# A change to a kernel

A Trainium2 kernel in Tile for eight cores. Each change is traced through the code before it is run; then its result is given, and at the end why.

## The inputs

From the reference program:

~~~python
kernel_name = 'mk_sandwich_d1_jaxref_r4_4d6cee'
~~~

The reference program's inputs, by name, type and shape, before any split over the cores:

~~~text
L0_attn_x: bfloat16 [8, 512, 256]
L0_attn_norm_w: bfloat16 [256]
L0_attn_norm_b: bfloat16 [256]
L0_attn_in_w: bfloat16 [1024, 256]
L0_attn_in_b: bfloat16 [1024]
L0_attn_conv_w: bfloat16 [512, 1, 4]
L0_attn_conv_b: bfloat16 [512]
L0_attn_xproj_w: bfloat16 [33, 512]
L0_attn_A_log: bfloat16 [16]
L0_attn_D: bfloat16 [512]
L0_attn_out_w: bfloat16 [256, 512]
L0_attn_out_b: bfloat16 [256]
L0_ffn_n1_w: bfloat16 [256]
L0_ffn_n2_w: bfloat16 [256]
L0_ffn_wq: bfloat16 [256, 256]
L0_ffn_wk: bfloat16 [256, 256]
L0_ffn_wv: bfloat16 [256, 256]
L0_ffn_wo: bfloat16 [256, 256]
L0_ffn_qn_w: bfloat16 [16]
L0_ffn_kn_w: bfloat16 [16]
L0_ffn_gate_w: bfloat16 [4, 256]
L0_ffn_e0_up: bfloat16 [512, 256]
L0_ffn_e0_down: bfloat16 [256, 512]
L0_ffn_e1_w1: bfloat16 [512, 256]
L0_ffn_e1_w2: bfloat16 [512, 256]
L0_ffn_e1_down: bfloat16 [256, 512]
L0_ffn_e2_l1: bfloat16 [512, 256]
L0_ffn_e2_l2: bfloat16 [512, 512]
L0_ffn_e2_l3: bfloat16 [512, 512]
L0_ffn_e2_l4: bfloat16 [256, 512]
L0_ffn_e3_down: bfloat16 [256, 256]
L0_ffn_e3_up: bfloat16 [512, 256]
L0_ffn_e3_out: bfloat16 [256, 512]
~~~

## The kernel

This version passes the check below.

~~~python
import concourse.bass as bass
import concourse.tile as tile
from concourse import mybir
from concourse.replica_groups import get_cc_xor_peer_info
ACT = mybir.ActivationFunctionType
ALU = mybir.AluOpType
F32 = mybir.dt.float32
F16 = mybir.dt.float16
BF16 = mybir.dt.bfloat16
AX = mybir.AxisListType
LN_EPS = 1e-5
RMS_EPS = 1.1920929e-07
FMAX = 3.0e38
def input_shard_spec():
    return {"L0_attn_x": (("core_a", "core_b", "hbm"), None, None)}
def kernel(tc, ins, outs):
    nc = tc.nc
    out = outs[0]
    v, s, g, pe, sp = nc.vector, nc.scalar, nc.gpsimd, nc.tensor, nc.sync
    I = {k.replace("L0_attn_", "a_").replace("L0_ffn_", "f_"): t[:] for k, t in ins.items()}
    from contextlib import ExitStack
    with ExitStack() as es:
        cst = es.enter_context(tc.sbuf_pool(name="cst", bufs=1))
        wk = es.enter_context(tc.sbuf_pool(name="wk", bufs=2))
        big = es.enter_context(tc.psum_pool(name="big", bufs=2))
        sm = es.enter_context(tc.psum_pool(name="sm", bufs=4))
        es.enter_context(tc.manual_schedule(engines={mybir.EngineType.Activation}))
        def C(shape, dt, name):
            return cst.tile(shape, dt, name=name)
        def W(shape, dt, name, bufs=2):
            return wk.tile(shape, dt, name=name, tag=name, bufs=bufs)
        def bigt(shape=(128, 4, 256)):
            return big.tile(list(shape), F32, name="bigp", tag="bigp")
        def smt(shape, dt=F32):
            return sm.tile(list(shape), dt, name="smp", tag="smp")
        def wload(key, name, O, nI, lo=0):
            t = C([128, nI, O], BF16, name)
            sp.dma_start_transpose(out=t[:], in_=I[key][lo:lo + O, :])
            return t
        s.preload_act_table(ACT.Silu)
        x_sb = C([128, 4, 256], BF16, "x_sb")
        xv = I["a_x"][0].rearrange("(t p) c -> p t c", p=128)
        sp.dma_start(out=x_sb[:, 0:2, :], in_=xv[:, 0:2, :])
        sp.dma_start(out=x_sb[:, 2:4, :], in_=xv[:, 2:4, :])
        in_wT = wload("a_in_w", "in_wT", 1024, 2)
        v1 = C([12, 128], BF16, "v1")
        v2 = C([12, 128], BF16, "v2")
        cw = C([4, 512], BF16, "cw")
        s.dma_start(out=v1[0:2, :], in_=I["a_norm_w"].rearrange("(n p) -> n p", p=128))
        s.dma_start(out=v1[2:4, :], in_=I["a_norm_b"].rearrange("(n p) -> n p", p=128))
        s.dma_start(out=v1[4:12, :], in_=I["a_in_b"].rearrange("(n p) -> n p", p=128))
        s.dma_start(out=cw[:], in_=I["a_conv_w"].rearrange("(n p) o k -> n (p o k)", p=128))
        s.dma_start(out=v2[0:4, :], in_=I["a_conv_b"].rearrange("(n p) -> n p", p=128))
        s.dma_start(out=v2[4:8, :], in_=I["a_D"].rearrange("(n p) -> n p", p=128))
        s.dma_start(out=v2[8:10, :], in_=I["f_n1_w"].rearrange("(n p) -> n p", p=128))
        s.dma_start(out=v2[10:12, :], in_=I["f_n2_w"].rearrange("(n p) -> n p", p=128))
        xp = C([16, 512], BF16, "xp")
        s.dma_start(out=xp[:], in_=I["a_xproj_w"][17:33, :])
        out_wT = wload("a_out_w", "out_wT", 256, 4)
        outb = C([1, 256], BF16, "outb")
        sp.dma_start(out=outb[:], in_=I["a_out_b"].unsqueeze(0))
        wqkv = C([128, 2, 768], BF16, "wqkv")
        for j, key in enumerate(("f_wq", "f_wk", "f_wv")):
            sp.dma_start_transpose(out=wqkv[:, :, 256 * j:256 * j + 256], in_=I[key])
        wrow = C([1, 2, 128], BF16, "wrow")
        sp.dma_start(out=wrow[:, 0, :].rearrange("o (a b) -> o a b", b=16), in_=I["f_qn_w"].unsqueeze(0).unsqueeze(0).broadcast_to([1, 8, 16]))
        sp.dma_start(out=wrow[:, 1, :].rearrange("o (a b) -> o a b", b=16), in_=I["f_kn_w"].unsqueeze(0).unsqueeze(0).broadcast_to([1, 8, 16]))
        woT = wload("f_wo", "woT", 192, 2, 64)
        gate = C([4, 256], BF16, "gate")
        sp.dma_start(out=gate[:], in_=I["f_gate_w"])
        w1T = wload("f_e1_w1", "w1T", 512, 2)
        w2T = wload("f_e1_w2", "w2T", 512, 2)
        l1T = wload("f_e2_l1", "l1T", 512, 2)
        e0uT = wload("f_e0_up", "e0uT", 512, 2)
        l2T = wload("f_e2_l2", "l2T", 512, 4)
        e3dnT = wload("f_e3_down", "e3dnT", 256, 2)
        l3T = wload("f_e2_l3", "l3T", 512, 4)
        e1dT = wload("f_e1_down", "e1dT", 192, 4, 64)
        e0dT = wload("f_e0_down", "e0dT", 192, 4, 64)
        e3uT = wload("f_e3_up", "e3uT", 512, 2)
        l4T = wload("f_e2_l4", "l4T", 192, 4, 64)
        e3oT = wload("f_e3_out", "e3oT", 192, 4, 64)
        zer = C([128, 512], BF16, "zer")
        g.memset(zer[:], 0.0)
        oneb = C([128, 128], BF16, "oneb")
        idb = C([128, 128], BF16, "idb")
        idh = C([128, 128], F16, "idh")
        g.memset(oneb[:], 1.0)
        for i_ in (idh, idb):
            g.affine_select(out=i_[:], in_=oneb[:], pattern=[[-1, 128]], compare_op=ALU.is_equal,
                            fill=0.0, base=0, channel_multiplier=1)
        def warm(n):
            ps = smt([128, 512])
            for _ in range(n):
                pe.matmul(ps[:], lhsT=zer[:, 0:128], rhs=zer[:], start=True, stop=True)
        warm(14)
        mh = C([128, 8], F32, "mh")
        g.memset(mh[:], -0.5)
        ee = C([128, 8], F32, "ee")
        g.memset(ee[:], 2.718281828459045)
        epsc = C([128, 1], F32, "epsc")
        g.memset(epsc[:], RMS_EPS)
        onesr = C([1, 128], BF16, "onesr")
        g.memset(onesr[:], 2.0)
        sixt = C([16, 128], BF16, "sixt")
        g.memset(sixt[:], 1.0 / 16)
        xiT = C([128, 4, 515], F16, "xiT")
        g.memset(xiT[:, :, 0:3], 0.0)
        vf = C([128, 24], F32, "vf")
        p = smt([128, 12], BF16)
        pe.transpose(out=p[:], in_=v1[:], identity=idb[0:12, 0:12])
        v.tensor_copy(out=vf[:, 0:12], in_=p[:])
        vg = C([128, 16], F32, "vg")
        p = smt([128, 28], BF16)
        cwv = cw[:].rearrange("n (p k) -> n p k", k=4)
        for k in range(4):
            pe.transpose(out=p[:, 12 + 4 * k:16 + 4 * k], in_=cwv[:, :, k], identity=idb[0:4, 0:4])
        pe.transpose(out=p[:, 0:12], in_=v2[:], identity=idb[0:12, 0:12])
        p_late = p
        OFF = {"norm_w": 0, "norm_b": 2, "in_b": 4, "conv_b": 12, "D": 16, "n1": 20, "n2": 22}
        def col(key, i):
            return vf[:, OFF[key] + i:OFF[key] + i + 1]
        dp1 = C([128, 4], F32, "dp1")
        dg = C([128, 4, 4, 128], F16, "dg")
        wc = C([128, 4, 128], F16, "wc")
        mw = C([128, 16], F32, "mw")
        gT = C([128, 2, 4], F16, "gT")
        va = C([128, 4, 16, 17], BF16, "va")
        def consts1():
            v.tensor_copy(out=vg[:], in_=p_late[:, 12:28])
            v.tensor_copy(out=vf[:, 12:24], in_=p_late[:, 0:12])
            for k in range(4):
                for n in range(4):
                    v.tensor_scalar(out=dg[:, k, n, :], in0=idh[:], scalar1=vg[:, 4 * k + n:4 * k + n + 1],
                                    scalar2=None, op0=ALU.mult)
            v.tensor_scalar(out=dp1[:], in0=vf[:, 16:20], scalar1=2.0, scalar2=1.0, op0=ALU.mult, op1=ALU.add)
        def consts2():
            ps = smt([128, 4, 128])
            for k in range(4):
                pe.matmul(ps[:, k, :], lhsT=xp[:, k * 128:(k + 1) * 128], rhs=sixt[:], start=True, stop=True)
            v.tensor_copy(out=wc[:], in_=ps[:])
        def consts3():
            wp = C([1, 128], F32, "wp")
            v.tensor_tensor(out=wp[:], in0=wrow[:, 0, :], in1=wrow[:, 1, :], op=ALU.mult)
            on1 = C([1, 16], F32, "on1")
            g.memset(on1[:], 1.0)
            ps = smt([128, 16])
            pe.matmul(ps[:], lhsT=wp[:], rhs=on1[:], start=True, stop=True)
            m1 = C([128, 2, 8], F32, "m1")
            m2 = C([128, 2, 8], F32, "m2")
            m3 = C([128, 2, 8], F32, "m3")
            g.memset(m1[:], 1.0)
            g.affine_select(out=m2[:], in_=m1[:], pattern=[[0, 2], [-16, 8]], compare_op=ALU.is_ge, fill=0.0,
                            base=0, channel_multiplier=1)
            g.affine_select(out=m3[:], in_=m2[:], pattern=[[0, 2], [16, 8]], compare_op=ALU.is_ge, fill=0.0,
                            base=15, channel_multiplier=-1)
            v.tensor_tensor(out=mw[:], in0=m3[:].rearrange("p a b -> p (a b)"), in1=ps[:], op=ALU.mult)
            g.memset(va[:, :, :, 16:17], 1.0)
        def consts4():
            pg = smt([128, 2, 4], BF16)
            for k in range(2):
                pe.transpose(out=pg[:, k, :], in_=gate[:, k * 128:(k + 1) * 128], identity=idb[0:4, 0:4])
            v.tensor_copy(out=gT[:], in_=pg[:])
        def pw(out_, in_, n):
            g.tensor_tensor(out=out_, in0=in_, in1=mh[:, 0:n], op=ALU.pow)
        rs1 = C([128, 4], F32, "rs1")
        vv = C([128, 4, 256], F16, "vv")
        xnT = C([128, 2, 512], F16, "xnT")
        def lnx(h):
            T = slice(2 * h, 2 * h + 2)
            N = slice(256 * h, 256 * h + 256)
            st = W([128, 2, 6], F32, "st")
            mv = W([128, 2, 2], F32, "mv")
            for t in range(2):
                v.bn_stats(out=st[:, t, :], in_=x_sb[:, 2 * h + t, :])
                v.bn_aggr(out=mv[:, t, :], in_=st[:, t, :])
            rr = W([128, 2, 2], F32, "rr")
            rv = W([128, 2], F32, "rv")
            v.tensor_scalar(out=rr[:, 1, :], in0=mv[:, :, 1], scalar1=1.0 + LN_EPS, scalar2=LN_EPS * LN_EPS,
                            op0=ALU.mult, op1=ALU.add)
            pw(rv[:], rr[:, 1, :], 2)
            v.tensor_scalar(out=rr[:, 0, :], in0=mv[:, :, 1], scalar1=LN_EPS, scalar2=0.25, op0=ALU.add, op1=ALU.mult)
            pw(rs1[:, T], rr[:, 0, :], 2)
            p = smt([128, 2, 2, 128], F16)
            for t in range(2):
                v.tensor_scalar(out=vv[:, 2 * h + t, :], in0=x_sb[:, 2 * h + t, :], scalar1=mv[:, t, 0:1],
                                scalar2=rv[:, t:t + 1], op0=ALU.subtract, op1=ALU.mult)
                for k in range(2):
                    pe.transpose(out=p[:, k, t, :], in_=vv[:, 2 * h + t, k * 128:(k + 1) * 128], identity=idh[:])
            for k in range(2):
                v.tensor_scalar(out=xnT[:, k, N], in0=p[:, k].rearrange("p a b -> p (a b)"),
                                scalar1=col("norm_w", k), scalar2=col("norm_b", k), op0=ALU.mult, op1=ALU.add)
        szT = C([128, 4, 512], F16, "szT")
        xcT = C([128, 4, 512], F16, "xcT")
        yT = C([128, 4, 512], F16, "yT")
        def inproj(h):
            N = slice(256 * h, 256 * h + 256)
            for half in range(2):
                ps = bigt()
                for m in range(4):
                    for k in range(2):
                        c0 = (4 * half + m) * 128
                        pe.matmul(ps[:, m, :], lhsT=in_wT[:, k, c0:c0 + 128], rhs=xnT[:, k, N], start=(k == 0), stop=(k == 1))
                    if half == 0:
                        v.tensor_scalar(out=xiT[:, m, 3 + 256 * h:259 + 256 * h], in0=ps[:, m, :], scalar1=col("in_b", m),
                                        scalar2=None, op0=ALU.add)
                    else:
                        s.activation(szT[:, m, N], ps[:, m, :], ACT.Silu, bias=col("in_b", 4 + m))
        def conv(h):
            N = slice(256 * h, 256 * h + 256)
            ps = bigt()
            for m in range(4):
                for k in range(4):
                    pe.matmul(ps[:, m, :], lhsT=dg[:, k, m, :], rhs=xiT[:, m, 256 * h + k:256 * h + k + 256],
                              start=(k == 0), stop=(k == 3))
                s.activation(xcT[:, m, N], ps[:, m, :], ACT.Silu, bias=col("conv_b", m))
        def gatey(h):
            N = slice(256 * h, 256 * h + 256)
            ps = smt([128, 256])
            for k in range(4):
                pe.matmul(ps[:], lhsT=wc[:, k, :], rhs=xcT[:, k, N], start=(k == 0), stop=(k == 3))
            th = W([128, 256], F16, "th")
            s.activation(th[:], ps[:], ACT.Tanh, scale=0.5)
            t1 = W([128, 4, 256], F16, "t1")
            for m in range(4):
                v.scalar_tensor_tensor(out=t1[:, m, :], in0=th[:], scalar=dp1[:, m:m + 1], in1=xcT[:, m, N],
                                       op0=ALU.add, op1=ALU.mult)
                v.tensor_tensor(out=yT[:, m, N], in0=t1[:, m, :], in1=szT[:, m, N], op=ALU.mult)
        x2 = C([128, 4, 256], F32, "x2")
        x3 = C([128, 4, 256], F32, "x3")
        cm = C([128, 4], F32, "cm")
        hT = C([128, 2, 512], F16, "hT")
        def outln(h):
            T = slice(2 * h, 2 * h + 2)
            r_sb = W([128, 2, 256], F32, "r_sb")
            st = W([128, 2, 6], F32, "st")
            mv = W([128, 2, 2], F32, "mv")
            ra = W([128, 2], F32, "ra")
            rsa = W([128, 2], F32, "rsa")
            for t in range(2):
                ps = smt([128, 256])
                tt = 2 * h + t
                for k in range(4):
                    pe.matmul(ps[:], lhsT=yT[:, k, tt * 128:(tt + 1) * 128], rhs=out_wT[:, k, :], start=(k == 0), stop=False)
                pe.matmul(ps[:], lhsT=onesr[:], rhs=outb[:], start=False, stop=True)
                v.scalar_tensor_tensor(out=r_sb[:, t, :], in0=x_sb[:, tt, :], scalar=rs1[:, tt:tt + 1], in1=ps[:],
                                       op0=ALU.mult, op1=ALU.add)
                v.bn_stats(out=st[:, t, :], in_=r_sb[:, t, :])
                v.bn_aggr(out=mv[:, t, :], in_=st[:, t, :])
            v.tensor_scalar(out=ra[:], in0=mv[:, :, 1], scalar1=4 * LN_EPS, scalar2=None, op0=ALU.add)
            pw(rsa[:], ra[:], 2)
            st3 = W([128, 2, 6], F32, "st3")
            mv3 = W([128, 2, 2], F32, "mv3")
            for t in range(2):
                tt = 2 * h + t
                v.scalar_tensor_tensor(out=x2[:, tt, :], in0=r_sb[:, t, :], scalar=rsa[:, t:t + 1], in1=x_sb[:, tt, :],
                                       op0=ALU.mult, op1=ALU.add)
                v.bn_stats(out=st3[:, t, :], in_=x2[:, tt, :])
                v.bn_aggr(out=mv3[:, t, :], in_=st3[:, t, :])
            rb = W([128, 2, 2], F32, "rb")
            rsb = W([128, 2, 2], F32, "rsb")
            v.tensor_scalar(out=rb[:, 1, :], in0=mv3[:, :, 1], scalar1=1.0 + RMS_EPS, scalar2=RMS_EPS * LN_EPS,
                            op0=ALU.mult, op1=ALU.add)
            pw(rsb[:, 1, :], rb[:, 1, :], 2)
            v.tensor_scalar(out=rb[:, 0, :], in0=mv3[:, :, 1], scalar1=LN_EPS, scalar2=None, op0=ALU.add)
            pw(rsb[:, 0, :], rb[:, 0, :], 2)
            hn = W([128, 2, 256], F16, "hn")
            p = smt([128, 2, 2, 128], F16)
            for t in range(2):
                tt = 2 * h + t
                v.tensor_scalar(out=hn[:, t, :], in0=x2[:, tt, :], scalar1=mv3[:, t, 0:1], scalar2=rsb[:, 1, t:t + 1],
                                op0=ALU.subtract, op1=ALU.mult)
                for k in range(2):
                    pe.transpose(out=p[:, k, t, :], in_=hn[:, t, k * 128:(k + 1) * 128], identity=idh[:])
            v.tensor_tensor(out=hT[:, :, 256 * h:256 * h + 256], in0=p[:].rearrange("p k a b -> p k (a b)"),
                            in1=vf[:, 20:22].unsqueeze(2).broadcast_to([128, 2, 256]), op=ALU.mult)
            nb = W([128, 2], F32, "nb")
            v.scalar_tensor_tensor(out=nb[:], in0=mv3[:, :, 0], scalar=-1.0, in1=rsb[:, 0, :], op0=ALU.mult, op1=ALU.mult)
            for t in range(2):
                s.activation(x3[:, 2 * h + t, :], x2[:, 2 * h + t, :], ACT.Identity, scale=rsb[:, 0, t:t + 1], bias=nb[:, t:t + 1])
            g.tensor_tensor(out=cm[:, T], in0=mv[:, :, 0], in1=rsa[:], op=ALU.mult)
        qT = C([128, 2, 512], F16, "qT")
        kTm = C([128, 16, 512], F16, "kTm")
        def qkv(h):
            N = slice(256 * h, 256 * h + 256)
            p = smt([128, 4, 2, 128], F16)
            for t in range(2):
                tt = 2 * h + t
                ps = bigt([128, 1024])
                for c0, w in ((0, 512), (512, 256)):
                    for k in range(2):
                        pe.matmul(ps[:, c0:c0 + w], lhsT=hT[:, k, tt * 128:(tt + 1) * 128], rhs=wqkv[:, k, c0:c0 + w],
                                  start=(k == 0), stop=(k == 1))
                sq = W([128, 512], F32, "sq")
                s.activation(sq[:], ps[:, 0:512], ACT.Square)
                ss = W([128, 32], F32, "ss")
                v.reduce_sum(out=ss[:], in_=sq[:].rearrange("p (a b) -> p a b", b=16), axis=AX.X)
                s.copy(out=va[:, tt, :, 0:16], in_=ps[:, 512:768].rearrange("p (h d) -> p h d", d=16))
                ln = W([128, 32], F32, "ln")
                s.activation(ln[:], ss[:], ACT.Ln, scale=1.0 / 16, bias=epsc[:])
                rs = W([128, 32], F32, "rs")
                s.activation(rs[:], ln[:], ACT.Exp, scale=-0.5)
                qk = W([128, 512], F16, "qk")
                v.tensor_tensor(out=qk[:].rearrange("p (a b) -> p a b", b=16), in0=ps[:, 0:512].rearrange("p (a b) -> p a b", b=16),
                                in1=rs[:].unsqueeze(2).broadcast_to([128, 32, 16]), op=ALU.mult)
                for b in range(4):
                    pe.transpose(out=p[:, b, t, :], in_=qk[:, b * 128:(b + 1) * 128], identity=idh[:])
            s.copy(out=qT[:, :, N], in_=p[:, 0:2].rearrange("p b t c -> p b (t c)"))
            kh = W([128, 2, 256], F16, "kh")
            v.tensor_copy(out=kh[:], in_=p[:, 2:4].rearrange("p b t c -> p b (t c)"))
            for hd in range(16):
                v.tensor_scalar(out=kTm[:, hd, N], in0=kh[:, hd // 8, :], scalar1=mw[:, hd:hd + 1], scalar2=None, op0=ALU.mult)
        def attn(h, av, heads_):
            if h == 0:
                plan = [(0, 0, 0, 256), (1, 1, 256, 128)]
                width, heads = 384, 2
            else:
                plan = [(0, 2, 0, 256), (1, 2, 256, 256), (2, 2, 512, 256), (3, 3, 768, 128)]
                width, heads = 896, 1
            for h0 in range(*heads_, heads):
                ps = bigt([128, 1024])
                pt = W([128, heads, width], BF16, f"pt{h}", 4)
                for hh in range(heads):
                    hd = h0 + hh
                    for kb, q0, c0, w in plan:
                        pe.matmul(ps[:, 512 * hh + c0:512 * hh + c0 + w], lhsT=kTm[:, hd, kb * 128:(kb + 1) * 128],
                                  rhs=qT[:, hd // 8, q0 * 128:q0 * 128 + w], start=True, stop=True)
                s.activation(pt[:], ps[:].rearrange("p (a b) -> p a b", a=heads)[:, :, 0:width], ACT.Exp, scale=0.25)
                if h == 0:
                    dg_ = [pt[:, :, 0:128], pt[:, :, 256:384]]
                else:
                    dg_ = [pt[:, :, 512:640], pt[:, :, 768:896]]
                for d_ in dg_:
                    g.affine_select(out=d_, in_=d_, pattern=[[0, heads], [1, 128]], compare_op=ALU.is_ge,
                                    fill=0.0, base=0, channel_multiplier=-1)
                for hh in range(heads):
                    hd = h0 + hh
                    for t in range(2):
                        tt = 2 * h + t
                        blks = [(kb, c0 + (tt - q0) * 128) for kb, q0, c0, w in plan if q0 <= tt]
                        for i, (kb, c0) in enumerate(blks):
                            pe.matmul(av[t][:, hd, :], lhsT=pt[:, hh, c0:c0 + 128], rhs=va[:, kb, hd, :],
                                      start=(i == 0), stop=(i == len(blks) - 1))
        xfT = C([128, 2, 512], F16, "xfT")
        def post(h, av):
            ao = W([128, 2, 256], F16, "ao")
            aoT = W([128, 2, 256], F16, "aoT")
            st = W([128, 2, 6], F32, "st5")
            mv = W([128, 2, 2], F32, "mv5")
            ms = W([128, 2], F32, "ms")
            rs = W([128, 2], F32, "rs5")
            p = smt([128, 2, 2, 128], F16)
            for t in range(2):
                rc = W([128, 16], F32, "rc")
                v.reciprocal(out=rc[:], in_=av[t][:, :, 16])
                v.tensor_tensor(out=ao[:, t, :].rearrange("p (h d) -> p h d", d=16), in0=av[t][:, :, 0:16],
                                in1=rc[:].unsqueeze(2).broadcast_to([128, 16, 16]), op=ALU.mult)
                for k in range(2):
                    pe.transpose(out=p[:, k, t, :], in_=ao[:, t, k * 128:(k + 1) * 128], identity=idh[:])
            v.tensor_copy(out=aoT[:], in_=p[:].rearrange("p k a b -> p k (a b)"))
            for t in range(2):
                tt = 2 * h + t
                ps = smt([128, 192])
                for k in range(2):
                    pe.matmul(ps[:], lhsT=aoT[:, k, t * 128:(t + 1) * 128], rhs=woT[:, k, :], start=(k == 0), stop=(k == 1))
                v.tensor_tensor(out=x3[:, tt, 64:256], in0=x3[:, tt, 64:256], in1=ps[:], op=ALU.add)
                v.bn_stats(out=st[:, t, :], in_=x3[:, tt, :])
                v.bn_aggr(out=mv[:, t, :], in_=st[:, t, :])
            v.tensor_tensor(out=ms[:], in0=mv[:, :, 0], in1=mv[:, :, 0], op=ALU.mult)
            v.scalar_tensor_tensor(out=ms[:], in0=ms[:], scalar=RMS_EPS, in1=mv[:, :, 1], op0=ALU.add, op1=ALU.add)
            pw(rs[:], ms[:], 2)
            xfh = W([128, 2, 256], F16, "xfh")
            p = smt([128, 2, 2, 128], F16)
            for t in range(2):
                tt = 2 * h + t
                v.tensor_scalar(out=xfh[:, t, :], in0=x3[:, tt, :], scalar1=rs[:, t:t + 1], scalar2=None, op0=ALU.mult)
                for k in range(2):
                    pe.transpose(out=p[:, k, t, :], in_=xfh[:, t, k * 128:(k + 1) * 128], identity=idh[:])
            v.tensor_tensor(out=xfT[:, :, 256 * h:256 * h + 256], in0=p[:].rearrange("p k a b -> p k (a b)"),
                            in1=vf[:, 22:24].unsqueeze(2).broadcast_to([128, 2, 256]), op=ALU.mult)
        tie = C([128, 2, 8], F32, "tie")
        g.memset(tie[:], -FMAX)
        for e in range(4):
            g.memset(tie[:, :, e:e + 1], -1e-30 * e)
        wts = C([128, 4, 4], F32, "wts")
        def router(h):
            ps = smt([128, 2, 4])
            for t in range(2):
                for k in range(2):
                    pe.matmul(ps[:, t, :], lhsT=xfT[:, k, (2 * h + t) * 128:(2 * h + t + 1) * 128], rhs=gT[:, k, :],
                              start=(k == 0), stop=(k == 1))
            lg = W([128, 2, 4], F32, "lg")
            v.tensor_scalar(out=lg[:], in0=ps[:], scalar1=FMAX, scalar2=-FMAX, op0=ALU.min, op1=ALU.max)
            sel = W([128, 2, 8], F32, "sel")
            g.memset(sel[:], -FMAX)
            v.tensor_tensor(out=sel[:, :, 0:4], in0=lg[:], in1=tie[:, :, 0:4], op=ALU.add)
            top = W([128, 2, 8], F32, "top")
            for t in range(2):
                v.max(out=top[:, t, :], in_=sel[:, t, :])
            el = W([128, 2, 4], F32, "el")
            v.tensor_tensor(out=el[:], in0=lg[:], in1=top[:, :, 0:1].broadcast_to([128, 2, 4]), op=ALU.subtract)
            ex = W([128, 2, 4], F32, "ex")
            g.tensor_tensor(out=ex[:].rearrange("p a b -> p (a b)"), in0=ee[:], in1=el[:].rearrange("p a b -> p (a b)"), op=ALU.pow)
            mk = W([128, 2, 4], F32, "mk")
            v.tensor_tensor(out=mk[:], in0=sel[:, :, 0:4], in1=top[:, :, 1:2].broadcast_to([128, 2, 4]), op=ALU.is_ge)
            me = W([128, 2, 4], F32, "me")
            v.tensor_tensor(out=me[:], in0=mk[:], in1=ex[:], op=ALU.mult)
            s1 = W([128, 2], F32, "s1")
            s2 = W([128, 2], F32, "s2")
            v.reduce_sum(out=s1[:], in_=ex[:], axis=AX.X)
            v.reduce_sum(out=s2[:], in_=me[:], axis=AX.X)
            v.scalar_tensor_tensor(out=s1[:], in0=s1[:], scalar=1e-8, in1=s2[:], op0=ALU.mult, op1=ALU.add)
            v.reciprocal(out=s2[:], in_=s1[:])
            v.tensor_tensor(out=wts[:, 2 * h:2 * h + 2, :], in0=me[:], in1=s2[:].unsqueeze(2).broadcast_to([128, 2, 4]), op=ALU.mult)
            v.tensor_scalar(out=wts[:, 2 * h:2 * h + 2, 1:2], in0=wts[:, 2 * h:2 * h + 2, 1:2], scalar1=0.5, scalar2=None, op0=ALU.mult)
        def upmm(wT_, src, nK, nM):
            ps = bigt()
            for m in range(nM):
                for k in range(nK):
                    pe.matmul(ps[:, m, :], lhsT=wT_[:, k, m * 128:(m + 1) * 128], rhs=src[:, k, :], start=(k == 0), stop=(k == nK - 1))
            return ps
        def up(wT_, src, nK, nM, name):
            ps = upmm(wT_, src, nK, nM)
            o = W([128, nM, 256], BF16, name)
            s.activation(o[:], ps[:, 0:nM, :], ACT.Gelu)
            return o
        def down(h, wT_, src, e):
            for t in range(2):
                tt = 2 * h + t
                ps = smt([128, 192])
                for k in range(4):
                    pe.matmul(ps[:], lhsT=src[:, k, t * 128:(t + 1) * 128], rhs=wT_[:, k, :], start=(k == 0), stop=(k == 3))
                v.scalar_tensor_tensor(out=x3[:, tt, 64:256], in0=ps[:], scalar=wts[:, tt, e:e + 1], in1=x3[:, tt, 64:256],
                                       op0=ALU.mult, op1=ALU.add)
        mid = {}
        def moe_a(h):
            xf = xfT[:, :, 256 * h:256 * h + 256]
            a1 = up(l1T, xf, 2, 4, "a1")
            ps1 = upmm(w1T, xf, 2, 4)
            th = W([128, 4, 256], F32, "thm", 1)
            s.activation(th[:], ps1[:], ACT.Tanh, scale=0.5)
            tm = W([128, 4, 256], F16, "tm")
            v.scalar_tensor_tensor(out=tm[:], in0=th[:], scalar=1.0, in1=ps1[:], op0=ALU.add, op1=ALU.mult)
            a2 = up(l2T, a1, 4, 4, "a2")
            ps2 = upmm(w2T, xf, 2, 4)
            h1 = W([128, 4, 256], BF16, "h1")
            v.tensor_tensor(out=h1[:], in0=tm[:], in1=ps2[:], op=ALU.mult)
            router(h)
            h0 = up(e0uT, xf, 2, 4, "h0")
            mid[h] = (h1, h0, a2)
        def moe_b(h):
            xf = xfT[:, :, 256 * h:256 * h + 256]
            h1, h0, a2 = mid[h]
            a3 = up(l3T, a2, 4, 4, "a3")
            b1 = up(e3dnT, xf, 2, 2, "b1")
            down(h, e1dT, h1, 1)
            b2 = up(e3uT, b1, 2, 4, "b2")
            down(h, e0dT, h0, 0)
            down(h, l4T, a3, 2)
            down(h, e3oT, b2, 3)
        PIECES = ((0, 2), (2, 1), (3, 1))
        ev = [C([128, 8, 256 * n], BF16, f"ev{i}") for i, (_, n) in enumerate(PIECES)]
        def fin(h):
            st = W([128, 2, 6], F32, "st4")
            mv = W([128, 2, 2], F32, "mv4")
            rf = W([128, 2], F32, "rf")
            rsf = W([128, 2], F32, "rsf")
            cf = W([128, 2], F32, "cf")
            tmp = W([128, 2, 256], F32, "tmp")
            for t in range(2):
                tt = 2 * h + t
                v.bn_stats(out=st[:, t, :], in_=x3[:, tt, :])
                v.bn_aggr(out=mv[:, t, :], in_=st[:, t, :])
                v.tensor_scalar(out=rf[:, t:t + 1], in0=mv[:, t, 1:2], scalar1=LN_EPS, scalar2=None, op0=ALU.add)
                pw(rsf[:, t:t + 1], rf[:, t:t + 1], 1)
                v.scalar_tensor_tensor(out=cf[:, t:t + 1], in0=mv[:, t, 0:1], scalar=rsf[:, t:t + 1], in1=cm[:, tt:tt + 1],
                                       op0=ALU.mult, op1=ALU.add)
                v.scalar_tensor_tensor(out=tmp[:, t, :], in0=x3[:, tt, :], scalar=rsf[:, t:t + 1], in1=x2[:, tt, :],
                                       op0=ALU.mult, op1=ALU.add)
                v.tensor_scalar(out=(ev[0][:, 0, t * 256:(t + 1) * 256] if h == 0 else ev[1 + t][:, 0, :]), in0=tmp[:, t, :], scalar1=cf[:, t:t + 1], scalar2=None, op0=ALU.subtract)
        def send(h, cc):
            for arm in tc.SwitchCoreId([mybir.EngineType.Pool], n=128):
                rank = arm.logical % 8
                if rank:
                    to = get_cc_xor_peer_info(arm.logical, rank)
                    cc.remote_dma(ev[h][:, rank, :], ev[h][:, 0, :], remote_sem=cc.sems[h], pid=to.peer_pid,
                                  routing_id=to.peer_routing_id, dma_engine_mask=to.peer_dma_mask)
                else:
                    cc.wait_entry_barrier(synchronizes=[ev[h][:]])
                    inc = sum(get_cc_xor_peer_info(arm.logical + r, r).peer_dma_mask.bit_count() for r in range(1, 8))
                    cc.wait_inc(cc.sems[h], inc, acquire=[ev[h][:]])
        def store(i):
            t0, n = PIECES[i]
            for t in range(n):
                sp.dma_start(out=out[:, (t0 + t) * 128:(t0 + t + 1) * 128, :].rearrange("r p c -> p r c"),
                             in_=ev[i][:, :, t * 256:(t + 1) * 256])
        lnx(0)
        lnx(1)
        consts1()
        inproj(0)
        conv(0)
        consts2()
        inproj(1)
        gatey(0)
        conv(1)
        consts3()
        gatey(1)
        s.preload_act_table_set("natural_log_exp_and_others")
        outln(0)
        consts4()
        qkv(0)
        outln(1)
        av0 = [smt([128, 16, 17]), smt([128, 16, 17])]
        attn(0, av0, (0, 10))
        qkv(1)
        attn(0, av0, (10, 16))
        post(0, av0)
        av1 = [smt([128, 16, 17]), smt([128, 16, 17])]
        attn(1, av1, (0, 16))
        post(1, av1)
        for e_ in ev:
            g.memset(e_[:], 0.0)
        with tc.collective(replica_groups=[list(range(8))], shared_outs=[e_[:] for e_ in ev], sems=3) as cc:
            moe_a(0)
            moe_b(0)
            fin(0)
            moe_a(1)
            send(0, cc)
            store(0)
            moe_b(1)
            fin(1)
            send(1, cc)
            store(1)
            send(2, cc)
            store(2)
~~~

## The check

Each version is built for the chip and then run in the instruction-level simulator with its race detector on. The run must end, and the outputs must be finite and agree with the reference within bounds. A version can fail by a data race, a semaphore race, a deadlock, NaN or inf, wrong values, a read of memory that it has not written, or a refusal by the build. The simulator fills memory that was never written with NaN and refuses most reads of bytes that still belong to an earlier tile. Tile gives a tile its slot at its first write; tiles of one tag take their slots in the order in which the code first writes them, while other ready work may be reordered; a deadlock over slots is found when the kernel is built.

## Change 1, to the kernel above

~~~diff
--- before.py
+++ after.py
@@ -23,7 +23,8 @@
         cst = es.enter_context(tc.sbuf_pool(name="cst", bufs=1))
         wk = es.enter_context(tc.sbuf_pool(name="wk", bufs=2))
         big = es.enter_context(tc.psum_pool(name="big", bufs=2))
-        sm = es.enter_context(tc.psum_pool(name="sm", bufs=4))
+        sm = es.enter_context(tc.psum_pool(name="sm", bufs=2))
+        avp = es.enter_context(tc.psum_pool(name="avp", bufs=2))
         es.enter_context(tc.manual_schedule(engines={mybir.EngineType.Activation}))
         def C(shape, dt, name):
             return cst.tile(shape, dt, name=name)
@@ -33,6 +34,8 @@
             return big.tile(list(shape), F32, name="bigp", tag="bigp")
         def smt(shape, dt=F32):
             return sm.tile(list(shape), dt, name="smp", tag="smp")
+        def avt(shape, dt=F32):
+            return avp.tile(list(shape), dt, name="avq", tag="avq")
         def wload(key, name, O, nI, lo=0):
             t = C([128, nI, O], BF16, name)
             sp.dma_start_transpose(out=t[:], in_=I[key][lo:lo + O, :])
@@ -111,12 +114,7 @@
         pe.transpose(out=p[:], in_=v1[:], identity=idb[0:12, 0:12])
         v.tensor_copy(out=vf[:, 0:12], in_=p[:])
         vg = C([128, 16], F32, "vg")
-        p = smt([128, 28], BF16)
         cwv = cw[:].rearrange("n (p k) -> n p k", k=4)
-        for k in range(4):
-            pe.transpose(out=p[:, 12 + 4 * k:16 + 4 * k], in_=cwv[:, :, k], identity=idb[0:4, 0:4])
-        pe.transpose(out=p[:, 0:12], in_=v2[:], identity=idb[0:12, 0:12])
-        p_late = p
         OFF = {"norm_w": 0, "norm_b": 2, "in_b": 4, "conv_b": 12, "D": 16, "n1": 20, "n2": 22}
         def col(key, i):
             return vf[:, OFF[key] + i:OFF[key] + i + 1]
@@ -127,12 +125,16 @@
         gT = C([128, 2, 4], F16, "gT")
         va = C([128, 4, 16, 17], BF16, "va")
         def consts1():
-            v.tensor_copy(out=vg[:], in_=p_late[:, 12:28])
-            v.tensor_copy(out=vf[:, 12:24], in_=p_late[:, 0:12])
+            p = smt([128, 28], BF16)
+            for k in range(4):
+                pe.transpose(out=p[:, 12 + 4 * k:16 + 4 * k], in_=cwv[:, :, k], identity=idb[0:4, 0:4])
+            pe.transpose(out=p[:, 0:12], in_=v2[:], identity=idb[0:12, 0:12])
+            v.tensor_copy(out=vg[:], in_=p[:, 12:28])
+            v.tensor_copy(out=vf[:, 12:24], in_=p[:, 0:12])
             for k in range(4):
                 for n in range(4):
-                    v.tensor_scalar(out=dg[:, k, n, :], in0=idh[:], scalar1=vg[:, 4 * k + n:4 * k + n + 1],
-                                    scalar2=None, op0=ALU.mult)
+                    (v if k < 2 else g).tensor_scalar(out=dg[:, k, n, :], in0=idh[:], scalar1=vg[:, 4 * k + n:4 * k + n + 1],
+                                                      scalar2=None, op0=ALU.mult)
             v.tensor_scalar(out=dp1[:], in0=vf[:, 16:20], scalar1=2.0, scalar2=1.0, op0=ALU.mult, op1=ALU.add)
         def consts2():
             ps = smt([128, 4, 128])
@@ -166,6 +168,7 @@
         rs1 = C([128, 4], F32, "rs1")
         vv = C([128, 4, 256], F16, "vv")
         xnT = C([128, 2, 512], F16, "xnT")
+        dr = C([128, 4, 128], F16, "dr")
         def lnx(h):
             T = slice(2 * h, 2 * h + 2)
             N = slice(256 * h, 256 * h + 256)
@@ -201,11 +204,14 @@
                     for k in range(2):
                         c0 = (4 * half + m) * 128
                         pe.matmul(ps[:, m, :], lhsT=in_wT[:, k, c0:c0 + 128], rhs=xnT[:, k, N], start=(k == 0), stop=(k == 1))
-                    if half == 0:
-                        v.tensor_scalar(out=xiT[:, m, 3 + 256 * h:259 + 256 * h], in0=ps[:, m, :], scalar1=col("in_b", m),
-                                        scalar2=None, op0=ALU.add)
-                    else:
+                if half == 0:
+                    v.tensor_tensor(out=xiT[:, :, 3 + 256 * h:259 + 256 * h], in0=ps[:],
+                                    in1=vf[:, 4:8].unsqueeze(2).broadcast_to([128, 4, 256]), op=ALU.add)
+                else:
+                    for m in range(4):
                         s.activation(szT[:, m, N], ps[:, m, :], ACT.Silu, bias=col("in_b", 4 + m))
+            for t in (2 * h, 2 * h + 1):
+                v.tensor_scalar(out=dr[:, t, :], in0=idh[:], scalar1=rs1[:, t:t + 1], scalar2=None, op0=ALU.mult)
         def conv(h):
             N = slice(256 * h, 256 * h + 256)
             ps = bigt()
@@ -213,6 +219,7 @@
                 for k in range(4):
                     pe.matmul(ps[:, m, :], lhsT=dg[:, k, m, :], rhs=xiT[:, m, 256 * h + k:256 * h + k + 256],
                               start=(k == 0), stop=(k == 3))
+            for m in range(4):
                 s.activation(xcT[:, m, N], ps[:, m, :], ACT.Silu, bias=col("conv_b", m))
         def gatey(h):
             N = slice(256 * h, 256 * h + 256)
@@ -221,39 +228,44 @@
                 pe.matmul(ps[:], lhsT=wc[:, k, :], rhs=xcT[:, k, N], start=(k == 0), stop=(k == 3))
             th = W([128, 256], F16, "th")
             s.activation(th[:], ps[:], ACT.Tanh, scale=0.5)
-            t1 = W([128, 4, 256], F16, "t1")
+            xs = W([128, 4, 256], F16, "xs")
+            v.tensor_tensor(out=xs[:], in0=xcT[:, :, N], in1=szT[:, :, N], op=ALU.mult)
             for m in range(4):
-                v.scalar_tensor_tensor(out=t1[:, m, :], in0=th[:], scalar=dp1[:, m:m + 1], in1=xcT[:, m, N],
+                v.scalar_tensor_tensor(out=yT[:, m, N], in0=th[:], scalar=dp1[:, m:m + 1], in1=xs[:, m, :],
                                        op0=ALU.add, op1=ALU.mult)
-                v.tensor_tensor(out=yT[:, m, N], in0=t1[:, m, :], in1=szT[:, m, N], op=ALU.mult)
         x2 = C([128, 4, 256], F32, "x2")
         x3 = C([128, 4, 256], F32, "x3")
         cm = C([128, 4], F32, "cm")
         hT = C([128, 2, 512], F16, "hT")
+        held = {}
+        def u2(h):
+            rsb, nb = held[h]
+            for t in range(2):
+                s.activation(x3[:, 2 * h + t, :], x2[:, 2 * h + t, :], ACT.Identity, scale=rsb[:, 0, t:t + 1], bias=nb[:, 0, t:t + 1])
         def outln(h):
             T = slice(2 * h, 2 * h + 2)
-            r_sb = W([128, 2, 256], F32, "r_sb")
             st = W([128, 2, 6], F32, "st")
             mv = W([128, 2, 2], F32, "mv")
             ra = W([128, 2], F32, "ra")
             rsa = W([128, 2], F32, "rsa")
-            for t in range(2):
-                ps = smt([128, 256])
-                tt = 2 * h + t
+            rps = []
+            for t in range(2):
+                ps = (smt if h else avt)([128, 256])
+                tt = 2 * h + t
+                pe.matmul(ps[:], lhsT=onesr[:], rhs=outb[:], start=True, stop=False)
+                pe.matmul(ps[:], lhsT=dr[:, tt, :], rhs=x_sb[:, tt, :], start=False, stop=False)
                 for k in range(4):
-                    pe.matmul(ps[:], lhsT=yT[:, k, tt * 128:(tt + 1) * 128], rhs=out_wT[:, k, :], start=(k == 0), stop=False)
-                pe.matmul(ps[:], lhsT=onesr[:], rhs=outb[:], start=False, stop=True)
-                v.scalar_tensor_tensor(out=r_sb[:, t, :], in0=x_sb[:, tt, :], scalar=rs1[:, tt:tt + 1], in1=ps[:],
-                                       op0=ALU.mult, op1=ALU.add)
-                v.bn_stats(out=st[:, t, :], in_=r_sb[:, t, :])
+                    pe.matmul(ps[:], lhsT=yT[:, k, tt * 128:(tt + 1) * 128], rhs=out_wT[:, k, :], start=False, stop=(k == 3))
+                v.bn_stats(out=st[:, t, :], in_=ps[:])
                 v.bn_aggr(out=mv[:, t, :], in_=st[:, t, :])
+                rps.append(ps)
             v.tensor_scalar(out=ra[:], in0=mv[:, :, 1], scalar1=4 * LN_EPS, scalar2=None, op0=ALU.add)
             pw(rsa[:], ra[:], 2)
             st3 = W([128, 2, 6], F32, "st3")
             mv3 = W([128, 2, 2], F32, "mv3")
             for t in range(2):
                 tt = 2 * h + t
-                v.scalar_tensor_tensor(out=x2[:, tt, :], in0=r_sb[:, t, :], scalar=rsa[:, t:t + 1], in1=x_sb[:, tt, :],
+                v.scalar_tensor_tensor(out=x2[:, tt, :], in0=rps[t][:], scalar=rsa[:, t:t + 1], in1=x_sb[:, tt, :],
                                        op0=ALU.mult, op1=ALU.add)
                 v.bn_stats(out=st3[:, t, :], in_=x2[:, tt, :])
                 v.bn_aggr(out=mv3[:, t, :], in_=st3[:, t, :])
@@ -264,20 +276,19 @@
             pw(rsb[:, 1, :], rb[:, 1, :], 2)
             v.tensor_scalar(out=rb[:, 0, :], in0=mv3[:, :, 1], scalar1=LN_EPS, scalar2=None, op0=ALU.add)
             pw(rsb[:, 0, :], rb[:, 0, :], 2)
+            nb = W([128, 2, 2], F32, "nb")
+            v.scalar_tensor_tensor(out=nb[:, 1, :], in0=mv3[:, :, 0], scalar=-1.0, in1=rsb[:, 1, :], op0=ALU.mult, op1=ALU.mult)
             hn = W([128, 2, 256], F16, "hn")
             p = smt([128, 2, 2, 128], F16)
             for t in range(2):
                 tt = 2 * h + t
-                v.tensor_scalar(out=hn[:, t, :], in0=x2[:, tt, :], scalar1=mv3[:, t, 0:1], scalar2=rsb[:, 1, t:t + 1],
-                                op0=ALU.subtract, op1=ALU.mult)
+                s.activation(hn[:, t, :], x2[:, tt, :], ACT.Identity, scale=rsb[:, 1, t:t + 1], bias=nb[:, 1, t:t + 1])
                 for k in range(2):
                     pe.transpose(out=p[:, k, t, :], in_=hn[:, t, k * 128:(k + 1) * 128], identity=idh[:])
             v.tensor_tensor(out=hT[:, :, 256 * h:256 * h + 256], in0=p[:].rearrange("p k a b -> p k (a b)"),
                             in1=vf[:, 20:22].unsqueeze(2).broadcast_to([128, 2, 256]), op=ALU.mult)
-            nb = W([128, 2], F32, "nb")
-            v.scalar_tensor_tensor(out=nb[:], in0=mv3[:, :, 0], scalar=-1.0, in1=rsb[:, 0, :], op0=ALU.mult, op1=ALU.mult)
-            for t in range(2):
-                s.activation(x3[:, 2 * h + t, :], x2[:, 2 * h + t, :], ACT.Identity, scale=rsb[:, 0, t:t + 1], bias=nb[:, t:t + 1])
+            v.scalar_tensor_tensor(out=nb[:, 0, :], in0=mv3[:, :, 0], scalar=-1.0, in1=rsb[:, 0, :], op0=ALU.mult, op1=ALU.mult)
+            held[h] = (rsb, nb)
             g.tensor_tensor(out=cm[:, T], in0=mv[:, :, 0], in1=rsa[:], op=ALU.mult)
         qT = C([128, 2, 512], F16, "qT")
         kTm = C([128, 16, 512], F16, "kTm")
@@ -286,16 +297,19 @@
             p = smt([128, 4, 2, 128], F16)
             for t in range(2):
                 tt = 2 * h + t
-                ps = bigt([128, 1024])
-                for c0, w in ((0, 512), (512, 256)):
+                if h:
+                    ps, pv = smt([128, 512]), smt([128, 256])
+                else:
+                    ps = bigt([128, 1024])
+                    pv = ps[:, 512:768]
+                for c0, w, o in ((0, 512, ps[:, 0:512]), (512, 256, pv[:] if h else pv)):
                     for k in range(2):
-                        pe.matmul(ps[:, c0:c0 + w], lhsT=hT[:, k, tt * 128:(tt + 1) * 128], rhs=wqkv[:, k, c0:c0 + w],
+                        pe.matmul(o, lhsT=hT[:, k, tt * 128:(tt + 1) * 128], rhs=wqkv[:, k, c0:c0 + w],
                                   start=(k == 0), stop=(k == 1))
                 sq = W([128, 512], F32, "sq")
                 s.activation(sq[:], ps[:, 0:512], ACT.Square)
                 ss = W([128, 32], F32, "ss")
                 v.reduce_sum(out=ss[:], in_=sq[:].rearrange("p (a b) -> p a b", b=16), axis=AX.X)
-                s.copy(out=va[:, tt, :, 0:16], in_=ps[:, 512:768].rearrange("p (h d) -> p h d", d=16))
                 ln = W([128, 32], F32, "ln")
                 s.activation(ln[:], ss[:], ACT.Ln, scale=1.0 / 16, bias=epsc[:])
                 rs = W([128, 32], F32, "rs")
@@ -305,26 +319,39 @@
                                 in1=rs[:].unsqueeze(2).broadcast_to([128, 32, 16]), op=ALU.mult)
                 for b in range(4):
                     pe.transpose(out=p[:, b, t, :], in_=qk[:, b * 128:(b + 1) * 128], identity=idh[:])
+                s.copy(out=va[:, tt, :, 0:16], in_=(pv[:] if h else pv).rearrange("p (h d) -> p h d", d=16))
             s.copy(out=qT[:, :, N], in_=p[:, 0:2].rearrange("p b t c -> p b (t c)"))
             kh = W([128, 2, 256], F16, "kh")
             v.tensor_copy(out=kh[:], in_=p[:, 2:4].rearrange("p b t c -> p b (t c)"))
             for hd in range(16):
-                v.tensor_scalar(out=kTm[:, hd, N], in0=kh[:, hd // 8, :], scalar1=mw[:, hd:hd + 1], scalar2=None, op0=ALU.mult)
-        def attn(h, av, heads_):
+                if hd % 3 == 2:
+                    s.activation(kTm[:, hd, N], kh[:, hd // 8, :], ACT.Copy, scale=mw[:, hd:hd + 1])
+                else:
+                    v.tensor_scalar(out=kTm[:, hd, N], in0=kh[:, hd // 8, :], scalar1=mw[:, hd:hd + 1], scalar2=None, op0=ALU.mult)
+        def attn(h, av, between={}):
             if h == 0:
                 plan = [(0, 0, 0, 256), (1, 1, 256, 128)]
                 width, heads = 384, 2
             else:
                 plan = [(0, 2, 0, 256), (1, 2, 256, 256), (2, 2, 512, 256), (3, 3, 768, 128)]
                 width, heads = 896, 1
-            for h0 in range(*heads_, heads):
+            n = 16 // heads
+            sps = {}
+            def scores(i):
                 ps = bigt([128, 1024])
-                pt = W([128, heads, width], BF16, f"pt{h}", 4)
                 for hh in range(heads):
-                    hd = h0 + hh
+                    hd = i * heads + hh
                     for kb, q0, c0, w in plan:
                         pe.matmul(ps[:, 512 * hh + c0:512 * hh + c0 + w], lhsT=kTm[:, hd, kb * 128:(kb + 1) * 128],
                                   rhs=qT[:, hd // 8, q0 * 128:q0 * 128 + w], start=True, stop=True)
+                sps[i] = ps
+            scores(0)
+            scores(1)
+            for i in range(n):
+                if i in between:
+                    between[i]()
+                ps = sps.pop(i)
+                pt = W([128, heads, width], BF16, f"pt{h}", 4)
                 s.activation(pt[:], ps[:].rearrange("p (a b) -> p a b", a=heads)[:, :, 0:width], ACT.Exp, scale=0.25)
                 if h == 0:
                     dg_ = [pt[:, :, 0:128], pt[:, :, 256:384]]
@@ -333,14 +360,16 @@
                 for d_ in dg_:
                     g.affine_select(out=d_, in_=d_, pattern=[[0, heads], [1, 128]], compare_op=ALU.is_ge,
                                     fill=0.0, base=0, channel_multiplier=-1)
+                if i + 2 < n:
+                    scores(i + 2)
                 for hh in range(heads):
-                    hd = h0 + hh
+                    hd = i * heads + hh
                     for t in range(2):
                         tt = 2 * h + t
                         blks = [(kb, c0 + (tt - q0) * 128) for kb, q0, c0, w in plan if q0 <= tt]
-                        for i, (kb, c0) in enumerate(blks):
+                        for j, (kb, c0) in enumerate(blks):
                             pe.matmul(av[t][:, hd, :], lhsT=pt[:, hh, c0:c0 + 128], rhs=va[:, kb, hd, :],
-                                      start=(i == 0), stop=(i == len(blks) - 1))
+                                      start=(j == 0), stop=(j == len(blks) - 1))
         xfT = C([128, 2, 512], F16, "xfT")
         def post(h, av):
             ao = W([128, 2, 256], F16, "ao")
@@ -427,7 +456,7 @@
         def down(h, wT_, src, e):
             for t in range(2):
                 tt = 2 * h + t
-                ps = smt([128, 192])
+                ps = avt([128, 192])
                 for k in range(4):
                     pe.matmul(ps[:], lhsT=src[:, k, t * 128:(t + 1) * 128], rhs=wT_[:, k, :], start=(k == 0), stop=(k == 3))
                 v.scalar_tensor_tensor(out=x3[:, tt, 64:256], in0=ps[:], scalar=wts[:, tt, e:e + 1], in1=x3[:, tt, 64:256],
@@ -496,30 +525,34 @@
                              in_=ev[i][:, :, t * 256:(t + 1) * 256])
         lnx(0)
         lnx(1)
+        inproj(0)
         consts1()
-        inproj(0)
         conv(0)
+        inproj(1)
         consts2()
-        inproj(1)
         gatey(0)
         conv(1)
+        gatey(1)
         consts3()
-        gatey(1)
         s.preload_act_table_set("natural_log_exp_and_others")
         outln(0)
         consts4()
         qkv(0)
-        outln(1)
-        av0 = [smt([128, 16, 17]), smt([128, 16, 17])]
-        attn(0, av0, (0, 10))
-        qkv(1)
-        attn(0, av0, (10, 16))
+        u2(0)
+        av0 = [avt([128, 16, 17]), avt([128, 16, 17])]
+        def b0():
+            outln(1)
+        def b1():
+            qkv(1)
+            u2(1)
+        attn(0, av0, {2: b0, 5: b1})
         post(0, av0)
-        av1 = [smt([128, 16, 17]), smt([128, 16, 17])]
-        attn(1, av1, (0, 16))
+        av1 = [avt([128, 16, 17]), avt([128, 16, 17])]
+        attn(1, av1)
         post(1, av1)
         for e_ in ev:
-            g.memset(e_[:], 0.0)
+            for c0 in range(0, e_.shape[2], 64):
+                g.memset(e_[:, :, c0:c0 + 64], 0.0)
         with tc.collective(replica_groups=[list(range(8))], shared_outs=[e_[:] for e_ in ev], sems=3) as cc:
             moe_a(0)
             moe_b(0)
~~~

### Trace

1. Hunks in order.
- Pools: `sm` goes from 4 to 2 bufs; new `avp`, 2 bufs, tag `avq`, helper `avt`.
- The `v1`/`v2` section: the second transpose group moves into `consts1`; half of `dg` goes to `g`.
- New constant `dr`, [128,4,128] F16, written in `inproj`.
- `inproj` half 0: one `tensor_tensor` over [128,4,256]. `conv`: its activations follow all the matmuls.
- `gatey`: `xs` replaces `t1`, and the product is regrouped.
- `outln`: `dr` matmul, statistics from PSUM, `hn` on ScalarE, `nb` widened, `u2` split out through `held`.
- `qkv`: for h=1, `ps` and `pv` are two `smp` tiles; the `va` copy moves later; every third `kTm` head goes to ScalarE.
- `attn`: scores run two ahead; `between` callbacks are added.
- `down` uses `avt`; the call order changes; the `ev` memsets are chunked.

2. PSUM space. `bigp` is 4 × 256 × 4 = 4096 bytes, two banks, times 2 bufs = 4 banks. `smp` has at most 2048 bytes per tile (`[128, 512]` F32, `[128,4,128]` F32, `[128,4,2,128]` F16), so 2 banks. `avq` is at most 16 × 17 × 4 = 1088 bytes, one bank each, so 2. The sum is 8 banks, all of PSUM and no more. In SBUF `r_sb` (2 × 2 KiB) leaves and `dr` (1 KiB) arrives, so space falls.

3. Early constants. Does anything read `vf[:, 12:24]` before `consts1` now writes it? `lnx` reads columns 0..3, `inproj(0)` reads `vf[:, 4:8]` and `col("in_b", 4 + m)`, columns 8..11; all come from the first transpose. The first read past 12 outside `consts1` is `col("conv_b", m)` in `conv(0)`, after `consts1()`. `dg` is also first read there, and `wc` is first read in `gatey(0)`, after `consts2()`.

4. `g.tensor_scalar` on `dg`: `idh`, `vg` and `dg` are all SBUF, so GpSimd's lack of PSUM access is not met. The merged `xiT` add has one PSUM input, `ps[:]`, and one SBUF input with a zero step, the form already used with `vf[:, 20:22]`.

5. `outln` arithmetic. `dr` is diag(`rs1`), so `dr` matmul `x_sb` gives rs1·x, the former `r_sb` term. Its F16 × BF16 operand pairing already occurs in `yT` against `out_wT`. The group opens with `start=True` on `onesr` and closes at `stop=(k == 3)`, one group per bank. F16 rounding of `rs1` costs about 5e-4 relative, comparable with F16 values already in the path. `rs1[:, t]` comes from `lnx`, before `inproj`. `bn_stats` on `ps[:]` and `scalar_tensor_tensor` with `in0=rps[t][:]` each read one PSUM tensor, legal under the one-PSUM-input rule that the Trainium skill's PSUM page gives for VectorE.

6. `hn` becomes rsb·x2 + nb with `nb[:, 1, :]` = −mean·rsb, equal to the old subtract-multiply, and it is written before the activation. `nb[:, 0, :]` is written in `outln` before `u2` reads it. `rsb` and `nb` have 2 bufs and are allocated only twice, so `held` keeps live tiles. `gatey`: (th+dp1)·(xc·sz) is the former product, in another grouping.

7. `outln` slots. For h=0 both `ps` are `avq`, read last by `x2`; `av0` then takes those slots. For h=1 `av0` holds both `avq` slots, and `outln(1)` takes both `smp` slots instead. Its `p` needs one of them; each is freed by an `x2` operation that does not depend on `p`. That chain has no cycle.

8. `qkv(1)`, the tightest place, with two `smp` slots A and B. First writes in code order: ps0, pv0, p, ps1, pv1.
- ps0 takes A, pv0 takes B.
- p first needs `qk`; that multiply is the last reader of ps0, so A becomes free and p takes A.
- pv0 is read by `s.copy(out=va...)`, which follows Exp on the manually ordered ScalarE and needs nothing from p. B becomes free; ps1 takes B.
- pv1 finds p in A and ps1 in B. p lives until `s.copy(out=qT...)` and the `kh` copy. ps1 is last read by the second `qk`, fed by Square, `reduce_sum`, Ln and Exp, none of which needs pv1. B becomes free and pv1 takes B.
- The second `va` copy then reads pv1, and the `qT` copy follows it.

Would pv1 be tied to A by rotation, with `qT` behind `va` on ScalarE closing a cycle? Slots come from a pool of free ones, so B is usable. Placing the `va` copy after Exp is what keeps ScalarE able to free ps1.

9. `attn(0)`: n = 8. `scores(0)` and `scores(1)` fill `bigp`. Trip 0: exp(0) frees one, `scores(2)` takes it. Trip 2: `b0` runs while scores 2 and 3 hold `bigp`; `outln(1)` uses none of it. Trip 5: scores 5 and 6 are held, and `qkv(1)` uses `smp` only. Trip 7: no further scores, `sps.pop(7)` is the tile made at trip 5. On ScalarE, `hn` of h=1 sits before exp(2); its inputs `yT`, `dr` and `x_sb` do not need exp(2). The `qkv(1)` activations before exp(5) do not need it either.

10. `attn(1)`: n = 16, `heads` = 1; last `scores(15)` issued at trip 13. `av1` waits for `post(0)` reading `av0`, and `post(0)` has no ScalarE work. `post` uses `smp` p, then ps per t; `aoT` frees p. `down` takes `avq` after `post(1)`.

11. Order of data. `u2(0)` writes `x3` before `post(0)` adds to it, and `u2(1)` precedes `post(1)`. `qkv(1)` writes `va` blocks 2, 3 and columns 256..511 of `kTm` and `qT`; `attn(0)` reads blocks 0, 1 and columns 0..255. `mw` and the ones column of `va` come from `consts3`, before `qkv(0)`.

12. `s.activation(kTm..., ACT.Copy, scale=mw[...])`: scale as a per-partition pointer with no bias. The Trainium skill's ScalarE page allows such a scale and puts copy and identity in every table set. The back end has its own operand handling for Copy, which leaves a small doubt at build.

13. The `ev` chunks 0..448 and 0..192 by 64 cover 512 and 256 columns exactly, before the collective opens.

14. Forecast: no failure was found. The riskiest new access is pv1's slot in `qkv(1)`; it is closed by the `qk` multiply, the last reader of ps1, together with the `va` copy standing after Exp. A pass is expected, with slight doubt over the Copy scale and the slot order.

Verdict before the run: it passes the check (chance of passing: 80 in 100).

### Result

The version passed the check.

## Why change 1 passed

A near version deadlocked:

~~~text
concourse.bass_interp.DeadlockException: Deadlock detected!
Tile avq_608 (needed by I-609, InstMatmult from kernel.py::255) is waiting for a slot of tag 'avq' (without tag= or offset=, a tile's tag is its name) of pool 'avp' (bufs=2); all of that tag's slots are held by avq_562, avq_563.
Tile bigp_659 (needed by I-660, InstMatmult from kernel.py::341) is waiting for a slot of tag 'bigp' (without tag= or offset=, a tile's tag is its name) of pool 'big' (bufs=2); all of that tag's slots are held by bigp_578, bigp_593.
If the tiles on a line above must be live at the same time, raise bufs= for their tag or give some of them another tag.
[cut]
~~~

From that version to this one:

~~~diff
--- before.py
+++ after.py
@@ -251,5 +251,5 @@
             rps = []
             for t in range(2):
-                ps = avt([128, 256])
+                ps = (smt if h else avt)([128, 256])
                 tt = 2 * h + t
                 pe.matmul(ps[:], lhsT=onesr[:], rhs=outb[:], start=True, stop=False)
@@ -298,8 +298,12 @@
             for t in range(2):
                 tt = 2 * h + t
-                ps = bigt([128, 1024])
-                for c0, w in ((0, 512), (512, 256)):
+                if h:
+                    ps, pv = smt([128, 512]), smt([128, 256])
+                else:
+                    ps = bigt([128, 1024])
+                    pv = ps[:, 512:768]
+                for c0, w, o in ((0, 512, ps[:, 0:512]), (512, 256, pv[:] if h else pv)):
                     for k in range(2):
-                        pe.matmul(ps[:, c0:c0 + w], lhsT=hT[:, k, tt * 128:(tt + 1) * 128], rhs=wqkv[:, k, c0:c0 + w],
+                        pe.matmul(o, lhsT=hT[:, k, tt * 128:(tt + 1) * 128], rhs=wqkv[:, k, c0:c0 + w],
                                   start=(k == 0), stop=(k == 1))
                 sq = W([128, 512], F32, "sq")
@@ -307,5 +311,4 @@
                 ss = W([128, 32], F32, "ss")
                 v.reduce_sum(out=ss[:], in_=sq[:].rearrange("p (a b) -> p a b", b=16), axis=AX.X)
-                s.copy(out=va[:, tt, :, 0:16], in_=ps[:, 512:768].rearrange("p (h d) -> p h d", d=16))
                 ln = W([128, 32], F32, "ln")
                 s.activation(ln[:], ss[:], ACT.Ln, scale=1.0 / 16, bias=epsc[:])
@@ -317,4 +320,5 @@
                 for b in range(4):
                     pe.transpose(out=p[:, b, t, :], in_=qk[:, b * 128:(b + 1) * 128], identity=idh[:])
+                s.copy(out=va[:, tt, :, 0:16], in_=(pv[:] if h else pv).rearrange("p (h d) -> p h d", d=16))
             s.copy(out=qT[:, :, N], in_=p[:, 0:2].rearrange("p b t c -> p b (t c)"))
             kh = W([128, 2, 256], F16, "kh")
~~~

The riskiest point is a callback inside `attn(0, av0, {2: b0, 5: b1})`. At trip 2 `av0` holds both `avq` slots until `post(0)` reads it, and scores 2 and 3 hold both `bigp` slots. `(smt if h else avt)([128, 256])` puts `outln(1)` in `smp`, where every slot it needs is freed by earlier work or by its own `x2` operations.

The near version used `avt` there. Its message has `avq_608` waiting while `avq_562` and `avq_563` (`av0`, whose two `avt` calls stand side by side, hence the consecutive numbers) hold the tag. The `hn` activation of h=1 comes before exp(2) on ScalarE, whose order is manual; exp(2) therefore never frees a `bigp` slot, and `bigp_659` (`scores(4)`, the next request after scores 2 and 3, which are `bigp_578` and `bigp_593`) waits as well. `post(0)` is never reached, so the cycle closes.

The second edit keeps `qkv(1)` out of `bigp` at trip 5, where scores 5 and 6 hold it and exp(5) follows that callback's ScalarE work. That cycle was not run by itself. Moving the `va` copy behind Exp lets `qk` release ps1 while pv1 waits for a slot; also not run alone.

The rule comes from the message and the code: a tile waits while its tag's slots are all held, and ScalarE keeps the written order.

On a chip. No chip run of this version is shown, and a pass in the simulator leaves that open.

The trace in hindsight. Steps 7 to 9 decided it: step 7 puts `outln(1)` in `smp` because `av0` holds `avq`, step 8 runs the five `smp` tiles of `qkv(1)` through two slots, step 9 counts scores 2 and 3, then 5 and 6, in `bigp`. Recounted, those numbers stand, as do the 8 PSUM banks and the 64-column chunks. Step 8's "Slots come from a pool of free ones" leans on the builder's allocator; the clean build agrees with it. The doubt in step 12 about `ACT.Copy` with a pointer scale is settled for this build and simulator only.

To carry over. When work is moved into the middle of a loop whose accumulators and prefetched tiles hold every slot of their tags, check that each tile it allocates uses another tag, and that no instruction on a manually ordered engine waits for a slot freed only by a later instruction there.
